# A change to a kernel

A Trainium2 kernel in raw Bass. Each change is traced through the code before it is run; then its result is given, and at the end why.

## The inputs

From the reference program:

~~~python
kernel_name = 'mk_adaln_ffn_d4_seqx_r8_fb1cd3'
~~~

The reference program's inputs, by name, type and shape:

~~~text
x: float32 [4, 256, 256]
fside_BxSxS_0: float32 [4, 256, 256]
cond_512: float32 [4, 64]
L0_cond_w: float32 [256]
L0_cond_u: float32 [256]
L0_ffn_w_gate: float32 [1024, 256]
L0_ffn_w_up: float32 [1024, 256]
L0_ffn_w_down: float32 [256, 1024]
L1_cond_w: float32 [256]
L1_cond_u: float32 [256]
L1_ffn_rw1: float32 [256, 128]
L1_ffn_rw2: float32 [128, 8]
L1_ffn_w1: float32 [8, 256, 1024]
L1_ffn_b1: float32 [8, 1024]
L1_ffn_w2: float32 [8, 1024, 256]
L1_ffn_b2: float32 [8, 256]
L2_cond_w: float32 [256]
L2_cond_u: float32 [256]
L2_ffn_wq_gate: int32 [704, 256]
L2_ffn_s_gate: float32 [704]
L2_ffn_wq_up: int32 [704, 256]
L2_ffn_s_up: float32 [704]
L2_ffn_wq_down: int32 [256, 704]
L2_ffn_s_down: float32 [256]
L3_cond_w: float32 [256]
L3_cond_u: float32 [256]
L3_ffn_ln_w: float32 [256]
L3_ffn_ln_b: float32 [256]
L3_ffn_W1: float32 [1024, 256]
L3_ffn_b1: float32 [1024]
L3_ffn_W2: float32 [256, 1024]
L3_ffn_b2: float32 [256]
~~~

## The kernel

This version passes the check below. Parts that the changes do not touch are left out, as marked.

~~~python
from contextlib import ExitStack
import concourse.bass as bass
from concourse import mybir
P = 128
ALU = mybir.AluOpType
ACT = mybir.ActivationFunctionType
F32 = mybir.dt.float32
F32R = mybir.dt.float32r
BF16 = mybir.dt.bfloat16
I32 = mybir.dt.int32
I16 = mybir.dt.int16
U32 = mybir.dt.uint32
AX = mybir.AxisListType
MAGIC = 1.5 * 2.0 ** 23
def bass_adaln_ffn_stack(nc: bass.Bass, A, out: bass.AP):
    B, S, C = A["x_bsc"].shape[0], 256, 256
    NT = B * S
    T = NT // P
    KC = C // P
# ... lines 20 to 22 left out
    E = A["moe_w1"].shape[0]
# ... lines 24 to 29 left out
    NB = C // 32
    RING = 3
    TILES = (2 * NT + E) // P + E
    with ExitStack() as ctx:
        def sb(name, shape, dt=F32):
            return ctx.enter_context(nc.sbuf_tensor(name, shape, dt))
        def sem(name):
            return ctx.enter_context(nc.semaphore(name))
        x = sb("x", [P, T, C])
        with nc.sbuf_tensor("y2r", [P, 2, 2, KC, 256], F32R) as y2r:
            pass
        v = sb("v", [P, KC, NT])
        with nc.sbuf_tensor("qgu", [P, 2, KC, HQ], F32R) as qgu:
            pass
        ek = sb("ek", [P, KC, NT])
        ekv = sb("ekv", [P, KC, NT])
        g = sb("g", [P, 2, KC, NT])
        y1 = sb("y1", [P, T, C])
        scr = sb("scr", [P, 7360])
        nf, nb, df, db, gv = (scr[:, i * NT:(i + 1) * NT] for i in range(5))
        decay = scr[:, 5 * NT:6 * NT + 1]
        template = scr[:, 6 * NT + 8:7 * NT + 9]
        ratio = sb("ratio", [P, 2, KC, NT])
        yT = sb("yT", [P, KC, NT])
# ... lines 54 to 59 left out
        identf = sb("identf", [P, P])
        identb = sb("identb", [P, P], BF16)
        pick = sb("pick", [P, P], BF16)
        onesf = sb("onesf", [P, P])
# ... lines 64 to 81 left out
        decay0 = [decay, big[:, 9216:9216 + NT + 1], decay, decay]
        silu0 = big[:, 15360:16384].rearrange("p (b n) -> p b n", b=2)
        W2_AT = KC * HI
        EW = W2_AT + IC * C
        hT = [yT[:, k].rearrange("p (c t) -> p c t", c=IC) for k in range(2)]
        W1_AT = RING * EW + NT
# ... lines 88 to 90 left out
        gcT = big[0:2 * E, RING * EW:RING * EW + NT]
        yr = [y1[:], g[:, 0].rearrange("p k (a c) -> p (k a) c", c=C)]
        qgu_i = scr[:, 0:3072].bitcast(I32).rearrange("p (m k h) -> p m k h", m=2, k=KC)
# ... lines 94 to 96 left out
        brf = scr[:, 5120:6400]
        lnb = scr[:, 6400:6656]
        br = scr[:, 6656:7296].bitcast(BF16)
        G = T // 2
# ... lines 101 to 127 left out
        wscale = small[:, 62:65]
        rw1 = sb("rw1", [P, KC, P])
        rw2 = sb("rw2", [P, E])
        cb = sb("cb", [2 * E, C])
        xg = sb("xg", [P, 3, C])
        ygT = sb("ygT", [P, 2, KC, P])
        nident = ygT[:, 0, 0]
        yo = sb("yo", [P, 2, C])
        squares0 = [xg[:, j // 2].bitcast(BF16)[:, (j % 2) * C:(j % 2 + 1) * C] for j in range(6)] + \
                   [yo[:, 0].bitcast(BF16)[:, j * C:(j + 1) * C] for j in range(2)]
# ... lines 138 to 144 stand in the diff
        mask = small[:, 320:448].rearrange("p (t k e) -> p t k e", t=T, k=2)
        nmask = small[:, 448:576].rearrange("p (t k e) -> p t k e", t=T, k=2)
        top = small[:, 576:592].rearrange("p (k t) -> p k t", k=2)
        idx = small[:, 592:608].rearrange("p (k t) -> p k t", k=2)
        act_e = small[:, 608:624].rearrange("p (k e) -> p k e", k=2)
        iota_e = small[:, 624:632]
        iota99 = small[:, 632:640]
        rmax = small[:, 640:648]
        rsum = small[:, 648:656]
        gc = small[:, 656:784].rearrange("p (t m e) -> p t m e", t=T, m=2)
        tmp64 = small[:, 784:848].rearrange("p (t e) -> p t e", t=T)
# ... lines 156 to 162 stand in the diff
        slot_of = sb("slot_of", [P, 3, 2 * T])
        in_slot = yT[:, 0].bitcast(BF16).rearrange("p (n q) -> p n q", n=2 * T)
        in_tile = yT[:, 1, 0:T * TILES].bitcast(BF16).rearrange("p (n j) -> p n j", n=2 * T)
# ... lines 166 to 171 stand in the diff
        tbase = small[:, 88:96]
        iota_t = sb("iota_t", [P, TILES])
        tcmp = sb("tcmp", [P, TILES, E])
        ex3 = small[:, 864:1120].rearrange("p (k n) -> p k n", k=4)
# ... lines 176 to 191 stand in the diff
            stat_sq stat_max stat_tok pow_ready scale_ready q_magic q_tr qT_ready gu_ready
            silu_ready z_ready sq2 amax2 rms2_in rms2_pow scale2 q2_magic q2_tr q2T_ready
            down_ready x_l0 sig1 yT_ready rh_ready rh_gelu logits lg_shift lg_exp masks_ready             gate_ready gcT_tr gcT_ready ps1_ready ps2_ready bias_ready l1_done             w3q w3t w3_copy l2_int xt2_tr sig2 y2_ready y2h_ready y2T_ready gu2_ready silu2_ready h2_ready down2 x_l2             r3_tr r3_copy sig3 y3_ready var3 pow3 hq3 hq3_tr hq3T u3_ready a3_ready g3_ready q3_ready
            q3_tr q3T_ready d3_ready ob_ready x_done stored w3_copy2 r3_copy2 bias_added br_ready b1_ready ld_b1 b1_turned b1s_ready w1_ready y1_stored a_ready b_ready rows_ps rows_ready ek_free zero_row""".split()
# ... lines 196 to 202 stand in the diff
            turns += [(p, c) for c in range(HC2)]
            if p == 0:
                turns += ["x1", "x2"]
            elif p + 2 < G:
                turns += [f"x{p + 2}"]
        bias_banks = (3, 4, 5, 7)
        def bank_of(turn):
            return ps[turns.index(turn) % 3]
        def freed(turn):
            n = turns.index(turn) - 3
# ... lines 213 to 216 left out
        def tile_cols(i):
            return slice(i * P, (i + 1) * P)
        def down_bank(i):
            return ps[4][:, 0:C] if i == T - 1 else ps[2][:, (i % 2) * C:(i % 2 + 1) * C]
# ... lines 221 to 224 left out
        def transpose_w3(pe, te):
            pe.wait_ge(s["w3q"], 2)
            for b in range(4):
                bank = ps[b][:].bitcast(BF16)
                for j in range(8):
                    if b < 2:
                        src = w3q[:, 0, j * C + b * P:j * C + (b + 1) * P]
# ... lines 232 to 237 left out
        def _(sp):
            sp.dma_start(cond[:], A["cond"].unsqueeze(0).to_broadcast([P, B, A["cond"].shape[1]])).then_inc(s["ld_small"], 16)
            sp.dma_start(wu[:], A["wu_cols"]).then_inc(s["ld_small"], 16)
            kT = A["kT"].rearrange("(k p) t -> p k t", p=P)
            sp.dma_start(v[:, 0], kT[:, 0]).then_inc(s["ld_v"], 16)
            sp.dma_start(v[:, 1], kT[:, 1]).then_inc(s["ld_v1"], 16)
            for m, n in enumerate(("gateT", "upT")):
                sp.dma_start(wgu[:, m], A[n].rearrange("(k p) h -> p k h", p=P)).then_inc(s["ld_wgu"], 16)
            sp.dma_start(wd, A["downT"].rearrange("(c p) n -> p c n", p=P)).then_inc(s["ld_wd"], 16)
            sp.dma_start(x[:], A["x_bsc"].rearrange("b (s p) c -> p (b s) c", p=P)).then_inc(s["ld_x"], 16)
            sp.dma_start(rw1[:], A["rw1"].rearrange("(k p) n -> p k n", p=P)).then_inc(s["ld_router"], 16)
            sp.dma_start(rw2[:], A["rw2"]).then_inc(s["ld_router"], 16)
            sp.dma_start(cb[E:2 * E, :], A["moe_b2"]).then_inc(s["ld_b2"], 16)
            sp.dma_start(sgu, A["s_gu"]).then_inc(s["ld_sgu"], 16)
            sp.wait_ge(s["zeroed"], 1)
            sp.dma_start(Y1[0:1, :], zeros[0:1, :]).then_inc(s["zero_row"], 16)
            sp.wait_ge(s["x_l0"], T)
            sp.dma_start(b1r, A["moe_b1"]).then_inc(s["ld_b1"], 16)
            for e in range(E):
                if e == RING:
                    sp.wait_ge(s["table_ready"], 1)
                if e >= RING:
                    last = sp.value_load(table[0:1, 2 * TILES + e - RING:2 * TILES + e - RING + 1], min_val=1, max_val=TILES)
                    sp.wait_ge(s["ps2_ready"], last)
                at = (e % RING) * EW
                sp.dma_start(big[:, at:at + W2_AT].rearrange("p (k i) -> p k i", k=KC),
                             A["moe_w1"][e].rearrange("(k p) i -> p k i", p=P)).then_inc(s["ld_w"], 16)
# ... lines 265 to 270 stand in the diff
                sp.dma_start(out_v[:, i], x[:, i]).then_inc(s["stored"], 16)
            sp.wait_ge(s["stored"], 16 * T)
        @block.gpsimd
        def _(pool):
            gp = nc.gpsimd
            steps = [0]
            def link(ins):
                steps[0] += 1
                ins.then_inc(s["pool_step"], 1)
                pool.wait_ge(s["pool_step"], steps[0])
            gp.memset(zeros[:], 0.0).then_inc(s["zeroed"], 1)
            gp.memset(tri[:], 1.0)
            gp.memset(reset, 1.0)
            gp.memset(identf[:], 0.0)
            gp.memset(nident, 0.0)
            gp.memset(onesf[:], 1.0)
            gp.memset(magic[:, 0:1], MAGIC)
            gp.memset(magic[:, 1:2], -MAGIC)
            gp.memset(pexp, -0.5)
            for w in (decay0[0], decay0[1], template):
                gp.memset(w[:, 0:NT + 1:S], 0.0)
            link(gp.iota(cand[:, 0, :].bitcast(I32), pattern=[[1, E]], base=0, channel_multiplier=0))
            gp.tensor_copy(iota_e, cand[:, 0, :].bitcast(I32))
            link(gp.iota(crow_i[:].bitcast(I32), pattern=[[0, 1]], base=0, channel_multiplier=1))
            gp.tensor_copy(iota_p[:, 0:1], crow_i[:].bitcast(I32))
            link(gp.iota(rowi[:, 0:1].bitcast(I32), pattern=[[0, 1]], base=1, channel_multiplier=1))
# ... lines 297 to 303 stand in the diff
            gp.affine_select(out=tri[:], in_=tri[:], compare_op=ALU.is_gt, fill=0.0, base=0,
                             pattern=[[1, P]], channel_multiplier=-1)
            gp.memset(reset.rearrange("p (e t) -> p e t", t=T)[:, :, 0:1], 0.0).then_inc(s["iota_done"], 1)
            link(gp.affine_select(out=identf[:], in_=identf[:], compare_op=ALU.not_equal, fill=1.0, base=0,
                                  pattern=[[-1, P]], channel_multiplier=1))
            gp.affine_select(out=nident, in_=nident, compare_op=ALU.not_equal, fill=-1.0, base=0,
                             pattern=[[-1, P]], channel_multiplier=1)
            gp.tensor_copy(identb[:], identf[:]).then_inc(s["consts"], 1)
            def power(i, src_sem, n, dst, src, dst_sem):
                pool.wait_ge(src_sem, n)
                gp.tensor_tensor(dst, src, pexp[:, 0:dst.shape[1]], ALU.pow).then_inc(dst_sem, 1)
            power(0, s["stat_tok"], 1, r_, ss, s["pow_ready"])
            for q in range(T // 2):
                power(q, s["rms2_in"], q + 1, r_[:, 2 * q:2 * q + 2], ss[:, 2 * q:2 * q + 2], s["rms2_pow"])
            for b in range(T // 2):
                pool.wait_ge(s["y1_ready"], b + 1)
                gp.dma_start(Y1[1 + 2 * b * P:1 + (2 * b + 2) * P, :].rearrange("(t p) c -> p t c", p=P),
                             y1[:, 2 * b:2 * b + 2]).then_inc(s["y1_stored"], 16)
# ... lines 322 to 356 stand in the diff
        def _(act):
            sc = nc.scalar
            steps = [0]
            def link(ins):
                steps[0] += 1
                ins.then_inc(s["act_step"], 1)
                act.wait_ge(s["act_step"], steps[0])
            act.wait_ge(s["ld_small"], 32)
            link(sc.activation(ew[:], wu[:, 0], ACT.Exp))
            link(sc.activation(ew[:], ew[:], ACT.Exp, scale=-1.0))
# ... lines 367 to 486 left out
            for h in range(2):
                for k in range(KC):
                    act.wait_ge(s["y1_tr"], 2 * h + k + 1)
# ... lines 490 to 500 left out
            def copy_w1(j):
                at = act.value_load(table[0:1, j:j + 1], min_val=0, max_val=(RING - 1) * EW)
                landed = act.value_load(table[0:1, TILES + j:TILES + j + 1], min_val=32, max_val=32 * E)
                act.wait_ge(s["ld_w"], landed)
                if j >= 3:
                    act.wait_ge(s["ps1_ready"], 2 * (j - 3) + 2)
                elif j == 2:
                    act.wait_ge(s["y1_stored"], 16 * (T // 2))
                sc.activation(w1c[j % 3], big[:, bass.ds(at, W2_AT)], ACT.Copy).then_inc(s["w1_ready"], 1)
            act.wait_ge(s["table_ready"], 1)
# ... lines 511 to 513 left out
            def copy_xT(j):
                act.wait_ge(s["xt_ready"], j + 1)
                if j >= 2:
                    act.wait_ge(s["ps1_ready"], 2 * (j - 1))
                sc.activation(ygT[:, j % 2].rearrange("p k t -> p (k t)"), ps[0][:, 0:C], ACT.Copy).then_inc(s["xt_copy"], 1)
            def gelu_tile(j):
                if j >= 2:
                    act.wait_ge(s["ps2_ready"], j - 1)
                for c in range(IC):
                    if c % 4 == 0:
                        act.wait_ge(s["ps1_ready"], 2 * j + c // 4 + 1)
                    ins = sc.activation(hT[j % 2][:, c], ps[1 + 2 * (j % 2) + c // 4][:, (c % 4) * P:(c % 4 + 1) * P], ACT.Gelu,
                                        bias=b1s[:, c, j:j + 1])
                    if c % 4 == 3:
                        ins.then_inc(s["h1_ready"], 1)
            def store_yo(j):
                act.wait_ge(s["ps2_ready"], j + 1)
# ... lines 531 to 538 stand in the diff
            copy_w1(1)
            def load_w3():
                act.wait_ge(s["ek_free"], 1)
                act.dma_start(w3nat[0].rearrange("p (c k) -> p c k", c=HC3),
                              A["w3a"].rearrange("(p c) k -> p c k", c=HC3)).then_inc(s["ld_w3"], 16)
                act.dma_start(w3nat[1].rearrange("p (c k) -> p c k", c=KC),
                              A["w3b"].rearrange("(c p) k -> p c k", p=P)).then_inc(s["ld_w3"], 16)
            def load_l2():
                for m, n in enumerate(("q_gateT", "q_upT")):
                    act.dma_start(qgu_i[:, m], A[n].rearrange("(k p) h -> p k h", p=P)).then_inc(s["ld_l2"], 16)
                act.dma_start(qd.bitcast(I32), A["q_downT"].rearrange("(c p) n -> p c n", p=P)).then_inc(s["ld_l2"], 16)
            def load_rows():
                act.wait_ge(s["ratio_ready"], 4)
                for dst, n in ((sdrow, "s_down"), (lnw, "ln_w"), (lnb, "ln_b"), (brf[:, 0:H3], "b3a"), (brf[:, H3:H3 + C], "b3b")):
                    act.dma_start(dst, A[n].unsqueeze(0).to_broadcast([P, A[n].shape[0]])).then_inc(s["ld_l3rows"], 16)
            for j in range(TILES):
                if j == 15:
                    load_w3()
                elif j == 17:
                    load_rows()
                elif j == 18:
# ... lines 560 to 619 left out
            def copy_ob(i):
# ... lines 621 to 623 left out
                sc.activation(ob[i % 2], ps[7][:, 0:C], ACT.Copy).then_inc(s["ob_ready"], 1)
            act.wait_ge(s["ld_sgu"], 16)
# ... lines 626 to 628 left out
            for p in range(G + 2):
                if 1 <= p <= G:
                    sigmoid_l3(p - 1)
                if p >= 1 and p + 1 < G:
# ... lines 633 to 635 left out
                if p < G:
# ... lines 637 to 639 left out
                if p < G:
# ... lines 641 to 643 left out
                if p >= 1 and p + 1 < G:
                    head_y2(p + 1)
                if p < G:
# ... lines 647 to 651 left out
                if 1 <= p <= G:
# ... lines 653 to 657 left out
                if 1 <= p <= G:
# ... lines 659 to 661 left out
        def _(dve):
            ve = nc.vector
            steps = [0]
            def link(ins):
                steps[0] += 1
                ins.then_inc(s["dve_step"], 1)
                dve.wait_ge(s["dve_step"], steps[0])
# ... lines 669 to 671 left out
            dve.wait_ge(s["ld_small"], 32)
            link(ve.tensor_reduce(tf[:, 0], cond[:], AX.X, ALU.add))
            ve.tensor_scalar(tf[:, 0], tf[:, 0], -1.0, 80.0, ALU.mult, ALU.min).then_inc(s["tf_sum"], 1)
            dve.wait_ge(s["ld_v"], 16)
# ... lines 676 to 686 left out
            def sweep(n, of_den, back=None):
# ... lines 688 to 699 left out
                if not back:
                    ve.tensor_tensor_scan(fwd, decay0[n][:, 0:NT], src, 0.0, ALU.mult, ALU.add).then_inc(s["swept"], 1)
                if back is not False:
                    ve.tensor_tensor_scan(bwd[:, ::-1], decay0[n][:, NT:0:-1], src[:, ::-1], 0.0,
# ... lines 704 to 718 left out
            def newton(n):
# ... lines 720 to 722 left out
                link(ve.scalar_tensor_tensor(d, d, 2.0, r0[n], ALU.subtract, ALU.mult))
            def y0_of(n):
                d = dc[n]
                dve.wait_ge(s["num_ps"], n + 1)
                for h in range(2):
                    c = slice(h * 512, (h + 1) * 512)
# ... lines 729 to 734 left out
            def rt1_of(n, b, src):
                c = slice((n % KC) * P, (n % KC + 1) * P)
                return ve.scalar_tensor_tensor(rt1[:, 2 * b:2 * b + 2, c], dc[n % 2][:, b * 256:(b + 1) * 256].rearrange("p (t c) -> p t c", t=2),
                                               tf[:, 0, b:b + 1], src.rearrange("p (t c) -> p t c", t=2), ALU.mult, ALU.mult)
            def late_ratio(n):
# ... lines 740 to 742 left out
                ve.tensor_tensor_scan(df, decay[:, 0:NT], ek[:, k], 0.0, ALU.mult, ALU.add)
                ve.tensor_tensor_scan(db[:, ::-1], decay[:, NT:0:-1], ek[:, k, ::-1], 0.0, ALU.mult, ALU.add)
                ve.tensor_tensor_scan(num, decay[:, 0:NT], ekv[:, k], 0.0, ALU.mult, ALU.add)
                ve.tensor_tensor_scan(nb[:, ::-1], decay[:, NT:0:-1], ekv[:, k, ::-1], 0.0, ALU.mult, ALU.add)
                dve.wait_ge(s["euk_ready"], n + 1)
                link(ve.tensor_tensor(gk, gk, ek[:, k], ALU.subtract))
# ... lines 749 to 759 left out
                for b in range(B):
                    c = slice(b * S, (b + 1) * S)
                    ins = ve.scalar_tensor_tensor(num[:, c], df[:, c], tf[:, 3, b:b + 1], num[:, c], ALU.mult, ALU.mult)
                ins.then_inc(s["ratio_ready"], 1)
                dve.wait_ge(s["ratio_ready"], n - 3)
# ... lines 765 to 771 left out
            link(ve.tensor_scalar(wmean, ps[7][:, 0:3], 1.0 / (C * H0), 1e-5, ALU.mult, ALU.max))
# ... lines 773 to 785 left out
            for h in range(2):
                ve.tensor_reduce(amax[:, 4 * h:4 * h + 4], y0t[:, 4 * h:4 * h + 4], AX.X, ALU.max,
# ... lines 788 to 791 left out
            ve.tensor_scalar(ss, ss, 1.0 / C, 1e-6, ALU.mult, ALU.add).then_inc(s["stat_tok"], 1)
# ... lines 793 to 801 left out
            int8_scale(slice(0, T), 1)
# ... lines 803 to 805 left out
            def q0T_of(q):
                dve.wait_ge(s["q_tr"], q + 1)
                ve.tensor_scalar(q0T[:, :, q * 256:(q + 1) * 256],
                                 ps[4 + (q + 2) % 4][:].rearrange("p (k t) -> p k t", k=KC), MAGIC, None,
                                 ALU.subtract).then_inc(s["qT_ready"], 1)
# ... lines 811 to 818 left out
            def amax_z(i):
                dve.wait_ge(s["z_ready"], 2 * i + 2)
                ve.tensor_reduce(amax[:, i:i + 1], z[:, i % 4], AX.X, ALU.max,
# ... lines 822 to 836 left out
            link(ve.scalar_tensor_tensor(dc[0], dc[0], 2.0, r0[2], ALU.subtract, ALU.mult))
            dve.wait_ge(s["ld_x"], 16)
            for p in range(T // 2):
                a, b = 2 * p, 2 * p + 1
                c = slice(a, a + 2)
# ... lines 842 to 855 left out
                elif p == 2:
# ... lines 857 to 861 left out
                elif p <= 2:
# ... lines 863 to 869 left out
                elif p == 1:
# ... lines 871 to 878 left out
            for b in range(T // 2):
# ... lines 880 to 882 left out
                elif b == 2:
# ... lines 884 to 886 left out
                ve.tensor_tensor(yb, yb, rt1[:, 2 * b:2 * b + 2], ALU.mult).then_inc(s["y1_ready"], 1)
# ... lines 888 to 893 left out
            link(ve.tensor_reduce(rmax, l_ps, AX.X, ALU.max))
            ve.tensor_tensor(lg, l_ps, rmax.unsqueeze(2).to_broadcast([P, T, E]), ALU.subtract).then_inc(s["lg_shift"], 1)
            dve.wait_ge(s["lg_exp"], 1)
            link(ve.tensor_reduce(rsum, pr, AX.X, ALU.add))
# ... lines 898 to 901 left out
            for k in range(2):
                link(ve.tensor_reduce(top[:, k], pr, AX.X, ALU.max))
                link(ve.tensor_tensor(cand, pr, top[:, k].unsqueeze(2).to_broadcast([P, T, E]), ALU.is_equal))
                link(ve.scalar_tensor_tensor(cand, cand, -99.0, io_99, ALU.mult, ALU.add))
                link(ve.tensor_reduce(idx[:, k], cand, AX.X, ALU.min))
# ... lines 907 to 911 left out
            dve.wait_ge(s["cum_ready"], 1)
            cum_ps, tot_ps = ps[3][:, 0:T * E], ps[3][:, T * E:2 * T * E]
            link(ve.tensor_tensor_scan(incl, reset, tot_ps, 0.0, ALU.mult, ALU.add))
            link(ve.tensor_tensor(offs, incl, tot_ps, ALU.subtract))
            link(ve.tensor_tensor(offs, offs, cum_ps, ALU.add))
            link(ve.tensor_scalar(nti, incl.rearrange("p (e t) -> p e t", t=T)[:, :, T - 1], 1.0 / P, 0.5 + 1.0 / 512, ALU.mult, ALU.add))
            link(ve.tensor_scalar(nti, nti, MAGIC, MAGIC, ALU.add, ALU.subtract))
            link(ve.tensor_tensor_scan(tend, onesf[:, 0:E], nti, 0.0, ALU.mult, ALU.add))
            link(ve.tensor_tensor(tbase, tend, nti, ALU.subtract))
            link(ve.tensor_scalar(tbase, tbase, float(P), None, ALU.mult))
            link(ve.scalar_tensor_tensor(slot, offs, 1.0, tbase.unsqueeze(2).to_broadcast([P, E, T]), ALU.add, ALU.add))
# ... lines 923 to 929 stand in the diff
            ve.scalar_tensor_tensor(slot_of[:, 1], slot_of[:, 0], -float(P), flat, ALU.mult, ALU.add)
            link(ve.tensor_tensor(in_tile, iota_t[:].unsqueeze(1).to_broadcast([P, 2 * T, TILES]),
                                  slot_of[:, 0].unsqueeze(2).to_broadcast([P, 2 * T, TILES]), ALU.is_equal))
            ve.tensor_tensor(holds[:, :, 0], in_tile, iota_i[:].rearrange("p k t -> p (k t)").unsqueeze(2).to_broadcast([P, 2 * T, TILES]), ALU.mult)
            ve.tensor_scalar(holds[:, :, 1], in_tile, iota_p[:, 1:2], None, ALU.mult).then_inc(s["b_ready"], 1)
            for k in range(2):
                c = slice(k * T, (k + 1) * T)
                ve.tensor_tensor(in_slot[:, c], iota_r[:].unsqueeze(1).to_broadcast([P, T, P]),
                                 slot_of[:, 1, c].unsqueeze(2).to_broadcast([P, T, P]), ALU.is_equal).then_inc(s["a_ready"], 1)
            link(ve.tensor_tensor(tcmp[:], iota_t[:].unsqueeze(2).to_broadcast([P, TILES, E]),
                                  tend.unsqueeze(1).to_broadcast([P, TILES, E]), ALU.is_ge))
            link(ve.tensor_reduce(te_[:, 0], tcmp[:], AX.X, ALU.add))
            link(ve.tensor_scalar(te_[:, 0], te_[:, 0], float(E - 1), None, ALU.min))
            link(ve.tensor_scalar(te_[:, 1], te_[:, 0], float(RING), -float(RING), ALU.is_ge, ALU.mult))
            link(ve.tensor_scalar(te_[:, 2], te_[:, 0], 2.0 * RING, -float(RING), ALU.is_ge, ALU.mult))
            link(ve.tensor_tensor(te_[:, 1], te_[:, 1], te_[:, 2], ALU.add))
            link(ve.tensor_tensor(te_[:, 1], te_[:, 1], te_[:, 0], ALU.add))
            ve.tensor_scalar(table[:, 0:TILES], te_[:, 1], float(EW), None, ALU.mult)
            ve.tensor_scalar(table[:, TILES:2 * TILES], te_[:, 0], 32.0, 32.0, ALU.mult, ALU.add)
            ve.tensor_scalar(of_tile[:], te_[:, 0], iota_p[:, 0:1], None, ALU.is_equal)
            ve.tensor_copy(table[:, 2 * TILES:], tend).then_inc(s["table_ready"], 1)
# ... lines 951 to 960 stand in the diff
            link(ve.tensor_tensor(gate, gate, tmp64, ALU.add))
            link(ve.tensor_reduce(act_e, ps[7][:, 0:2 * T * E].rearrange("p (t k e) -> p k e t", t=T, k=2), AX.X, ALU.add))
            link(ve.tensor_scalar(act_e, act_e, 1.0, None, ALU.min))
            for k in range(2):
                link(ve.tensor_tensor(nmask[:, :, k], nmask[:, :, k], act_e[:, k].unsqueeze(1).to_broadcast([P, T, E]), ALU.mult))
                link(ve.tensor_tensor(nmask[:, :, k], nmask[:, :, k], top[:, k].unsqueeze(2).to_broadcast([P, T, E]), ALU.mult))
            link(ve.tensor_tensor(coef, nmask[:, :, 0], nmask[:, :, 1], ALU.add))
            ve.tensor_tensor(gate, gate, coef, ALU.add).then_inc(s["gate_ready"], 1)
            def block_scales(n=64, ex3=ex3):
                link(ve.tensor_scalar(ex3[:, 0, 0:n].bitcast(I32), ex3[:, 0, 0:n].bitcast(I32), 0x7F800000, None, ALU.bitwise_and))
# ... lines 971 to 975 left out
            dve.wait_ge(s["ld_w3"], 32)
            for m in range(2):
                w3v = w3nat[m].rearrange("p (n j) -> p n j", j=32)
                half = ex_w[m][:, 1].unsqueeze(2).to_broadcast([P, 64, 32])
                link(ve.tensor_reduce(ex_w[m][:, 0], w3v, AX.X, ALU.max, apply_absolute_value=True))
# ... lines 981 to 983 left out
                ve.tensor_tensor(w3q[:, m].rearrange("p (n j) -> p n j", j=32), w3v, half, ALU.subtract).then_inc(s["w3q"], 1)
            dve.wait_ge(s["ld_l2"], 48)
            dve.wait_ge(s["w3q"], 2)
            ve.tensor_scalar(qgu[:], qgu_i, 128.0, None, ALU.subtract)
            dve.wait_ge(s["ld_l3rows"], 16 * 5)
            ve.scalar_tensor_tensor(qd, qd.bitcast(I32), 128.0, sdrow.unsqueeze(1).to_broadcast([P, HC2, C]),
                                    ALU.subtract, ALU.mult).then_inc(s["l2_int"], 1)
            for b in range(2):
                dve.wait_ge(s["w3t"], b + 1)
                ve.tensor_copy(w3T[:, 0, b * 1024:(b + 1) * 1024], ps[b][:].bitcast(BF16)).then_inc(s["w3_copy"], 1)
            for b in range(2):
                dve.wait_ge(s["r3_tr"], b + 1)
                ve.tensor_copy(r3t[:, 2 * b:2 * b + 2].rearrange("p t c -> p (t c)"), ps[4 + b][:]).then_inc(s["r3_copy"], 1)
            dve.wait_ge(s["br_ready"], 1)
            ve.tensor_copy(b1t.rearrange("p (r i) -> p r i", r=HC3),
                           br[:, 0:H3].rearrange("p (i r) -> p r i", r=HC3)).then_inc(s["b1_ready"], 1)
            def pair(w, p):
                return w[:, 2 * p:2 * p + 2].rearrange("p t c -> p (t c)")
            def combine(p):
# ... lines 1003 to 1009 stand in the diff
            def scale_y2(p):
                dve.wait_ge(s["sig2"], p + 1)
                c = slice(256 * p, 256 * (p + 1))
                ve.tensor_tensor(yT[:, :, c], yT[:, :, c], ratio[:, 0, :, c], ALU.mult).then_inc(s["y2_ready"], 1)
            def rest_y2(p):
                dve.wait_ge(s["y2h_ready"], p + 1)
                c = slice(256 * p, 256 * (p + 1))
                if p >= 2:
                    dve.wait_ge(s["gu2_ready"], HC2 * (p - 1))
                ve.tensor_tensor(y2r[:, p % 2, 1], yT[:, :, c], y2r[:, p % 2, 0].bitcast(F32), ALU.subtract).then_inc(s["y2T_ready"], 1)
# ... lines 1020 to 1043 left out
            def norm_apply(p):
                for t in range(2):
                    ins = ve.scalar_tensor_tensor(xh[:, t], res[:, 2 * p + t], mv3[:, 2 * p + t, 0:1], lnw, ALU.subtract, ALU.mult)
# ... lines 1047 to 1051 left out
            def norm_scales(p):
                hb3 = hb.rearrange("p t (n j) -> p (t n) j", j=32)
                link(ve.tensor_reduce(ex3[:, 0, 0:16], hb3, AX.X, ALU.max, apply_absolute_value=True))
                link(block_scales(16))
            def norm_quant(p):
# ... lines 1057 to 1062 left out
                ve.tensor_tensor(hq[p % 2].rearrange("p t (n j) -> p (t n) j", j=32), xh3,
                                 ex3[:, 1, 0:16].unsqueeze(2).to_broadcast([P, 16, 32]), ALU.subtract).then_inc(s["hq3"], 1)
# ... lines 1065 to 1068 left out
            def gelu_scales(i):
                dve.wait_ge(s["g3_ready"], i + 1)
                top3 = ex3[:, 0, 0:32]
                link(ve.tensor_reduce(top3, gl3[i % 2].rearrange("p (r n q) -> p n r q", r=HC3, q=4), AX.XY, ALU.max, apply_absolute_value=True))
                link(ve.tensor_scalar(top3.bitcast(I32), top3.bitcast(I32), 0x7F800000, None, ALU.bitwise_and))
                link(ve.tensor_scalar(top3, top3, 2.0 ** -120, None, ALU.max))
                bits = top3.bitcast(I32).unsqueeze(2).to_broadcast(by_block)
                ve.tensor_scalar(inverse.bitcast(I16).rearrange("p (n q) -> p n q", q=4), bits, -1.0 / 65536, 260.0 * 128, ALU.mult, ALU.add)
                link(ve.tensor_scalar(unit.bitcast(I16).rearrange("p (n q) -> p n q", q=4), bits, 1.0 / 65536, -6.0 * 128, ALU.mult, ALU.add))
            def gelu_quant(i):
# ... lines 1079 to 1082 left out
                link(ve.tensor_scalar(t, t, MAGIC, MAGIC, ALU.add, ALU.subtract))
# ... lines 1084 to 1094 left out
            dve.wait_ge(s["ld_sgu"], 16)
# ... lines 1096 to 1098 left out
            for p in range(G + 2):
                if 1 <= p <= G:
                    add_l2(p - 1)
                if 3 <= p <= G:
                    finish_tile(2 * p - 5)
                if 1 <= p <= G:
                    norm_stats(p - 1)
                if p >= 1 and p + 1 < G:
                    scale_y2(p + 1)
                if p < G:
# ... lines 1109 to 1111 left out
                if 1 <= p <= G:
                    norm_apply(p - 1)
                if p < G:
                    gate_l2(p, 1)
                if 1 <= p <= G:
                    norm_scales(p - 1)
                if p < G:
                    gate_l2(p, 2)
                if p >= 1 and p + 1 < G:
                    rest_y2(p + 1)
                if 1 <= p <= G:
                    norm_quant(p - 1)
                if p < G:
                    gate_l2(p, 3)
                if 2 <= p <= G:
# ... lines 1127 to 1129 left out
                if p < G:
# ... lines 1131 to 1134 left out
                if 1 <= p <= G:
# ... lines 1136 to 1140 left out
                if p + 2 < G:
# ... lines 1142 to 1145 left out
        def _(pe):
            te = nc.tensor
            def add_up(bank, n, part, of_den, tiles):
# ... lines 1149 to 1151 left out
                if part == 0:
                    pe.wait_ge(s["ek_ready" if of_den else "ekv_ready"], k + 1)
                elif part == 1:
                    pe.wait_ge(s["euk_ready" if of_den else "gv0_ready"], n + 1)
                else:
                    pe.wait_ge(s["swept"], 4 * n + (part - 1) + (0 if of_den else 2))
                src, unit = ((minus, nident), (plus, identf[:]), (fwd, identf[:]), (bwd, identf[:]))[part]
                for i in tiles:
                    at = i - tiles[0]
                    ins = te.matmul(ps[bank + at // 4][:, (at % 4) * P:(at % 4 + 1) * P], src[:, tile_cols(i)], unit,
                                    start=(part == 0 and at % 4 == 0), stop=(part == 3 and at % 4 == 3))
                if part == 3:
                    ins.then_inc(s["den_ps" if of_den else "num_ps"], 1)
            def add_all(bank, n, of_den, tiles=tuple(range(T))):
                for part in range(4):
                    add_up(bank, n, part, of_den, tiles)
# ... lines 1168 to 1171 left out
            te.matmul(ps[7][:, 0:3], onesf[:], wsum, start=True, stop=True).then_inc(s["wabs_sum"], 1)
# ... lines 1173 to 1178 left out
            for part in range(3):
                add_up(2, 2, part, False, tuple(range(T)))
# ... lines 1181 to 1190 left out
            def turn_y0(q):
                for i in (2 * q, 2 * q + 1):
                    pe.wait_ge(s["q_magic"], i + 1)
                    for k in range(KC):
                        ins = te.transpose(ps[4 + (q + 2) % 4][:, k * 256 + (i % 2) * P:k * 256 + (i % 2 + 1) * P],
                                           y0t[:, i, k * P:(k + 1) * P], identf[:])
                ins.then_inc(s["q_tr"], 1)
            def turn(i):
                pe.wait_ge(s["q2_magic"], i + 1)
                for h in range(2):
                    if i >= 1:
                        pe.wait_ge(s["q2T_ready"], 2 * i - 1 + h)
                    for c in range(4):
                        ins = te.transpose(ps[h][:, c * P:(c + 1) * P], z[:, i % 4, (4 * h + c) * P:(4 * h + c + 1) * P], identf[:])
# ... lines 1205 to 1225 left out
            for p in range(1, T // 2):
# ... lines 1227 to 1233 left out
                elif p == 2:
# ... lines 1235 to 1258 left out
            def ratio_to_tokens(l, bank, dst_sem):
                for i in range(T):
                    for k in range(KC):
                        ins = te.transpose(ps[bank + i // 2][:, (i % 2) * C + k * P:(i % 2) * C + (k + 1) * P],
                                           ratio[:, l % 2, k, tile_cols(i)], identf[:])
# ... lines 1264 to 1266 left out
            for h in range(2):
                pe.wait_ge(s["y1_ready"], 2 * h + 2)
                for k in range(KC):
                    for i in range(4):
                        ins = te.transpose(ps[4 + 2 * h + k][:, i * P:(i + 1) * P], y1[:, 4 * h + i, k * P:(k + 1) * P], identf[:])
                    ins.then_inc(s["y1_tr"], 1)
# ... lines 1273 to 1283 left out
            te.matmul(ps[3][:, T * E:2 * T * E], onesf[:], msum, start=True, stop=True)
            te.matmul(ps[7][:, 0:2 * T * E], onesf[:], small[:, 320:448], start=True, stop=True).then_inc(s["cum_ready"], 1)
# ... lines 1286 to 1291 left out
            def turn_gates(h):
# ... lines 1293 to 1295 left out
                else:
                    pe.wait_ge(s["rows_ready"], 1)
                for i in range(4):
                    ins = te.transpose(ps[6][0:2 * E, i * P:(i + 1) * P], gc[:, 4 * h + i].rearrange("p m e -> p (m e)"), identf[:])
                ins.then_inc(s["gcT_tr"], 1)
            def x_transpose(j):
                pe.wait_ge(ld_xg[j % 3], 16 * (j // 3 + 1))
                if j >= 1:
                    pe.wait_ge(s["xt_copy"], j)
                for k in range(KC):
                    ins = te.transpose(ps[0][:, k * P:(k + 1) * P], xg[:, j % 3, k * P:(k + 1) * P], identf[:])
                ins.then_inc(s["xt_ready"], 1)
            def down_tile(j, at):
                pe.wait_ge(s["h1_ready"], 2 * j + 2)
                if j >= 2:
                    pe.wait_ge(s["yo_ready"], j - 1)
                for c in range(IC):
                    ins = te.matmul(ps[5 + 2 * (j % 2)][:, 0:C], hT[j % 2][:, c], big[:, bass.ds(at + (W2_AT + c * C), C)],
                                    start=(c == 0), stop=(c == IC - 1))
                ins.then_inc(s["ps2_ready"], 1)
            pe.wait_ge(s["table_ready"], 1)
# ... lines 1317 to 1322 left out
            for j in range(TILES):
                at = pe.value_load(table[0:1, j:j + 1], min_val=0, max_val=(RING - 1) * EW)
                pe.wait_ge(s["w1_ready"], j + 1)
                pe.wait_ge(s["xt_copy"], j + 1)
                if j >= 2:
                    pe.wait_ge(s["h1_ready"], 2 * (j - 1))
                for c in range(IC):
# ... lines 1330 to 1332 left out
                    if c % 4 == 3:
                        ins.then_inc(s["ps1_ready"], 1)
# ... lines 1335 to 1340 left out
                before = at
            down_tile(TILES - 1, before)
            transpose_w3(pe, te)
            pe.wait_ge(s["ratio_ready"], 4)
            pe.wait_ge(s["yo_ready"], TILES)
# ... lines 1346 to 1350 left out
            pe.wait_ge(s["ld_b2"], 16)
            pe.wait_ge(s["ld_cb"], 16)
            pe.wait_ge(s["gcT_ready"], 2)
            for i in range(T):
                ins = te.matmul(ps[bias_banks[i // 2]][:, (i % 2) * C:(i % 2 + 1) * C], gcT[:, tile_cols(i)], cb[:], start=True, stop=True)
                if i % 2:
                    ins.then_inc(s["bias_ready"], 1)
            def x_to_channels(p):
# ... lines 1359 to 1362 left out
                for k in range(KC):
                    for t in range(2):
                        ins = te.transpose(bank_of(f"x{p}")[:, k * 256 + t * P:k * 256 + (t + 1) * P],
                                           x[:, 2 * p + t, k * P:(k + 1) * P], identf[:])
                ins.then_inc(s["xt2_tr"], 1)
            def gate_up_l2(p, c):
# ... lines 1369 to 1372 left out
                for part in range(2):
                    if c == 0:
                        pe.wait_ge(s["y2T_ready" if part else "y2h_ready"], p + 1)
                    for m in range(2):
                        for k in range(KC):
                            ins = te.matmul(bank_of((p, c))[:, m * 256:(m + 1) * 256], qgu[:, m, k, c * P:(c + 1) * P],
                                            y2r[:, p % 2, part, k], start=(part == 0 and m == 0 and k == 0),
                                            stop=(part == 1 and m == 1 and k == KC - 1))
                ins.then_inc(s["gu2_ready"], 1)
            def down_l2(p, t):
# ... lines 1383 to 1385 left out
                for c in range(HC2):
                    ins = te.matmul(ps[3][:, t * C:(t + 1) * C], h2T[p % 2][:, c, t * P:(t + 1) * P], qd[:, c],
# ... lines 1388 to 1399 left out
            def up_l3(i):
                pe.wait_ge(s["hq3T"], i // 2 + 1)
                for h in range(2):
                    if i >= 1:
                        pe.wait_ge(s["a3_ready"], 2 * i - 1 + h)
                    elif h == 0:
# ... lines 1406 to 1409 left out
                    te.matmul(ps[4 + h][:], pick[:], b1t[:, h * 512:(h + 1) * 512], start=False, stop=True).then_inc(s["u3_ready"], 1)
# ... lines 1411 to 1419 left out
            def down_l3(i):
# ... lines 1421 to 1423 left out
                else:
                    pe.wait_ge(s["bias_added"], G)
                for c in range(HC3):
                    te.matmul(ps[7][:, 0:C], q3T[i % 2][:, c], w3T[:, 1, c * C:(c + 1) * C], start=(c == 0), stop=False)
                te.matmul(ps[7][:, 0:C], pick[:], br[:, H3:H3 + C], start=False, stop=True).then_inc(s["d3_ready"], 1)
            x_to_channels(0)
            pe.wait_ge(s["l2_int"], 1)
            for p in range(G + 2):
                if p >= 1 and p + 1 < G:
                    x_to_channels(p + 1)
                if p < G:
# ... lines 1435 to 1437 left out
                if p < G:
# ... lines 1439 to 1441 left out
                if p < G:
                    for c in range(2, HC2):
                        gate_up_l2(p, c)
                if 1 <= p <= G:
# ... lines 1446 to 1449 left out
                if p < G:
# ... lines 1451 to 1453 left out
                if 1 <= p <= G:
                    up_l3(2 * p - 1)
                if p < G:
# ... lines 1457 to 1459 left out
def kernel(**inputs):
# ... lines 1461 to 1464 left out
    B, S, C = a["x"].shape
# ... lines 1466 to 1470 left out
    arrays = {
        "x_bsc": a["x"],
        "xT": a["x"].reshape(B * S, C).T,
        "kT": a["fside_BxSxS_0"].reshape(B * S, C).T,
# ... lines 1475 to 1499 left out
    A = {n[3:]: nc.dram_tensor(n, w.shape, mybir.dt.from_np(w.dtype), kind="ExternalInput").ap()
         for n, w in arrays.items()}
    out = nc.dram_tensor("out_x", (B, S, C), F32, kind="ExternalOutput").ap()
# ... lines 1503 to 1505 left out
~~~

## The check

Each version is built for the chip and then run in the instruction-level simulator with its race detector on. The run must end, and the outputs must be finite and agree with the reference within bounds. A version can fail by a data race, a semaphore race, a deadlock, NaN or inf, wrong values, a read of memory that it has not written, or a refusal by the build. The simulator fills memory that was never written with NaN and refuses most reads of bytes that still belong to an earlier tile. The race detector takes semaphore waits and drains, with what follows from them, as order. Queue order serves between TensorE's matmuls and transposes, except in the row-tile case below; on another engine it does not order a compute instruction's write after an earlier compute instruction's read, whatever the distance. It also counts as data races, when nothing orders them, two engines on one PSUM bank and 32-partition quadrant, reads included; two matmuls from different row tiles of one tiling mode into one bank and quadrant; and two Pool instructions in which different Q7 cores both read or both write the same 16 partitions, the cores being counted from each operand's start partition. A wait on an engine's compute instruction covers its earlier compute instructions. Most reads of SBUF or PSUM bytes last written under another tensor's name are refused, padding included.

## Change 1, to the kernel above

~~~diff
--- before.py
+++ after.py
@@ -138,7 +138,7 @@
         zeros = sb("zeros", [P, C])
         tri = sb("tri", [P, P])
         Y1 = nc.dram_tensor("token_rows", (1 + NT, C), F32, kind="Internal").ap()
-        YG = nc.dram_tensor("slot_outputs", (TILES * P, C), F32, kind="Internal").ap()
+        YT = nc.dram_tensor("choice_rows", (1 + 2 * NT + E, C), F32, kind="Internal").ap()
         lg = small[:, 128:192].rearrange("p (t e) -> p t e", t=T)
         pr = small[:, 192:256].rearrange("p (t e) -> p t e", t=T)
         cand = small[:, 256:320].rearrange("p (t e) -> p t e", t=T)
@@ -156,7 +156,6 @@
         rt = sb("rt", [P, 6, T * E])
         msum, incl, offs, slot, reset, ctiles = (rt[:, i] for i in range(6))
         posf = small[:, 96:112].rearrange("p (k t) -> p k t", k=2)
-        posi = sb("posi", [P, 2, T], U32)
         iota_p = sb("iota_p", [P, 2])
         iota_r = sb("iota_r", [P, P], BF16)
         iota_i = sb("iota_i", [P, 2, T], BF16)
@@ -166,6 +165,8 @@
         holds = yT[:, 1, 256:256 + T * 2 * TILES].bitcast(BF16).rearrange("p (n m j) -> p n m j", n=2 * T, m=2)
         rowf = sb("rowf", [P, 2, TILES])
         rowi = sb("rowi", [P, TILES], U32)
+        rowo = sb("rowo", [P, TILES], U32)
+        row_c = sb("row_c", [P, 3, TILES])
         of_tile = sb("of_tile", [P, TILES])
         nti = small[:, 72:80]
         tend = small[:, 80:88]
@@ -176,16 +177,14 @@
         ex_w = [ex3, tcmp[:].rearrange("p t e -> p (t e)").rearrange("p (k n) -> p k n", k=3)]
         te_ = sb("te_", [P, 3, TILES])
         table = sb("table", [P, 2 * TILES + E], I32)
-        crow = sb("crow", [P, E])
-        crow_f = sb("crow_f", [P, 1])
         crow_i = sb("crow_i", [P, 1], U32)
         sgu = small[:, 848:860].rearrange("p (m c) -> p m c", m=2)
         st3 = small[:, 1120:1168].rearrange("p (t s) -> p t s", t=T)
         mv3 = small[:, 1168:1184].rearrange("p (t s) -> p t s", t=T)
         pexp = small[:, 1184:1192]
         hrT = db
-        NAMES = """zeroed ld_sgu ld_v ld_small ld_w ld_w3 ld_cb y1_ready y1_tr cum_ready pos_ready
-            table_ready crow_ready xt_ready xt_copy h1_ready ld_b2
+        NAMES = """zeroed ld_sgu ld_v ld_small ld_w ld_w3 ld_cb y1_ready y1_tr cum_ready
+            table_ready rowo_ready xt_ready xt_copy h1_ready ld_b2
             yo_ready ld_v1 ld_wgu ld_wd ld_x ld_router ld_l2 ld_l3rows consts iota_done
             act_step dve_step pool_step tf_sum tf_ready tf2_ready decay_ready sx_ready ek_raw ek_ready ekv_ready clamped euk_ready
             ratio_ready gv0_ready swept den_ps num_ps dc_ready n3_taken r0_ready num_used wabs wabs_sum wscale_ready w_ternary y0_ready
@@ -196,7 +195,7 @@
         s = {n: sem(n) for n in NAMES}
         ld_xg = [sem(f"ld_xg_{i}") for i in range(3)]
         yg_stored = [sem(f"yg_stored_{i}") for i in range(2)]
-        ld_yr = [sem(f"ld_yr_{i}") for i in range(T)]
+        ld_yr = [sem(f"ld_yr_{p}") for p in range(G)]
         block = ctx.enter_context(nc.Block())
         turns = ["x0"]
         for p in range(G):
@@ -265,6 +264,15 @@
                 sp.dma_start(big[:, at + W2_AT:at + EW].rearrange("p (c n) -> p c n", c=IC),
                              A["moe_w2"][e].rearrange("(c p) n -> p c n", p=P)).then_inc(s["ld_w"], 16)
                 sp.wait_ge(s["ld_w"], 32 * (e + 1))
+            for b in range(2):
+                sp.wait_ge(yg_stored[b], 16 * (TILES // 2))
+            sp.dma_start(cb[0:E, :], YT[1 + 2 * NT:1 + 2 * NT + E, :]).then_inc(s["ld_cb"], 16)
+            sp.wait_ge(s["ratio_ready"], 4)
+            sp.wait_ge(s["ps1_ready"], 2 * TILES)
+            for p in range(G):
+                for k in range(2):
+                    at = 1 + k * NT + 2 * p * P
+                    sp.dma_start(yr[k][:, 2 * p:2 * p + 2], YT[at:at + 2 * P, :].rearrange("(t p) c -> p t c", p=P)).then_inc(ld_yr[p], 16)
             out_v = out.rearrange("b (s p) c -> p (b s) c", p=P)
             for i in range(T):
                 sp.wait_ge(s["x_done"], i + 1)
@@ -297,7 +305,7 @@
             gp.tensor_copy(iota_p[:, 1:2], rowi[:, 0:1].bitcast(I32))
             link(gp.iota(xg[:, 0, 0:P].bitcast(I32), pattern=[[1, P]], base=0, channel_multiplier=0))
             gp.tensor_copy(iota_r[:], xg[:, 0, 0:P].bitcast(I32))
-            link(gp.iota(xg[:, 1, 0:2 * T].bitcast(I32), pattern=[[0, 2], [1, T]], base=0, channel_multiplier=0))
+            link(gp.iota(xg[:, 1, 0:2 * T].bitcast(I32), pattern=[[1, 2 * T]], base=0, channel_multiplier=0))
             gp.tensor_copy(iota_i[:], xg[:, 1, 0:2 * T].bitcast(I32).rearrange("p (k t) -> p k t", k=2))
             link(gp.iota(table[:, 0:TILES], pattern=[[1, TILES]], base=0, channel_multiplier=0))
             gp.tensor_copy(iota_t[:], table[:, 0:TILES])
@@ -322,35 +330,39 @@
             pool.wait_ge(s["y1_stored"], 16 * (T // 2))
             pool.wait_ge(s["zero_row"], 16)
             pool.wait_ge(s["rows_ready"], 1)
-            for j in range(TILES):
-                if j >= 3:
-                    pool.wait_ge(s["xt_ready"], j - 2)
-                gp.indirect_dma_start(out=xg[:, j % 3], out_offset=None, in_=Y1,
-                                      in_offset=bass.IndirectOffsetOnAxis(ap=rowi[:, j:j + 1], axis=0)).then_inc(ld_xg[j % 3], 16)
-            for j in range(3):
-                pool.wait_ge(ld_xg[j], 16 * (TILES // 3))
-            link(gp.memset(pick[:], 0.0))
-            for row in (0, 64, 96):
-                link(gp.memset(pick[row:row + 1, :], 1.0))
-            pool.wait_ge(s["ld_l3rows"], 16 * 5)
-            link(gp.tensor_copy(br, brf))
-            link(gp.tensor_tensor(brf[64:P], brf[64:P], br[64:P], ALU.subtract))
-            link(gp.tensor_copy(br[64:P], brf[64:P]))
-            link(gp.tensor_tensor(brf[96:P], brf[96:P], br[96:P], ALU.subtract))
-            gp.tensor_copy(br[96:P], brf[96:P]).then_inc(s["br_ready"], 1)
-            pool.wait_ge(s["br_ready"], 1)
-            for b in range(2):
-                pool.wait_ge(yg_stored[b], 16 * (TILES // 2))
-            pool.wait_ge(s["crow_ready"], 1)
-            pool.wait_ge(s["pos_ready"], 1)
-            pool.wait_ge(s["ratio_ready"], 4)
-            gp.indirect_dma_start(out=cb[0:E, :], out_offset=None, in_=YG,
-                                  in_offset=bass.IndirectOffsetOnAxis(ap=crow_i[0:E, :], axis=0)).then_inc(s["ld_cb"], 16)
-            for i in range(T):
-                for k in range(2):
-                    gp.indirect_dma_start(out=yr[k][:, i], out_offset=None, in_=YG,
-                                          in_offset=bass.IndirectOffsetOnAxis(ap=posi[:, k, i:i + 1], axis=0))\
-                      .then_inc(ld_yr[i], 16)
+            def bias_term(n):
+                if n == 0:
+                    link(gp.memset(pick[:], 0.0))
+                    for row in (0, 64, 96):
+                        link(gp.memset(pick[row:row + 1, :], 1.0))
+                    pool.wait_ge(s["ld_l3rows"], 16 * 5)
+                    link(gp.tensor_copy(br, brf))
+                elif n == 4:
+                    gp.tensor_copy(br[96:P], brf[96:P]).then_inc(s["br_ready"], 1)
+                elif n == 2:
+                    link(gp.tensor_copy(br[64:P], brf[64:P]))
+                else:
+                    part = slice(64, P) if n == 1 else slice(96, P)
+                    link(gp.tensor_tensor(brf[part], brf[part], br[part], ALU.subtract))
+            for j in range(TILES + 5):
+                if j < TILES:
+                    if j >= 3:
+                        pool.wait_ge(s["xt_ready"], j - 2)
+                    gp.indirect_dma_start(out=xg[:, j % 3], out_offset=None, in_=Y1,
+                                          in_offset=bass.IndirectOffsetOnAxis(ap=rowi[:, j:j + 1], axis=0)).then_inc(ld_xg[j % 3], 16)
+                if j == 5:
+                    pool.wait_ge(s["rowo_ready"], 1)
+                if j >= 6:
+                    pool.wait_ge(yg_stored[(j - 6) % 2], 16 * ((j - 6) // 2 + 1))
+                if j >= TILES:
+                    if j == TILES:
+                        for b in range(3):
+                            pool.wait_ge(ld_xg[b], 16 * (TILES // 3))
+                    bias_term(j - TILES)
+                if j >= 5:
+                    pool.wait_ge(s["yo_ready"], j - 4)
+                    gp.indirect_dma_start(out=YT, out_offset=bass.IndirectOffsetOnAxis(ap=rowo[:, j - 5:j - 4], axis=0),
+                                          in_=yo[:, (j - 5) % 2], in_offset=None).then_inc(yg_stored[(j - 5) % 2], 16)
             for p in range(G):
                 power(p, s["var3"], p + 1, r_[:, 2 * p:2 * p + 2], ss[:, 2 * p:2 * p + 2], s["pow3"])
         @block.scalar
@@ -531,8 +543,6 @@
                 if j >= 2:
                     act.wait_ge(yg_stored[j % 2], 16 * (j // 2))
                 sc.activation(yo[:, j % 2], ps[5 + 2 * (j % 2)][:, 0:C], ACT.Copy).then_inc(s["yo_ready"], 1)
-                act.wait_ge(s["yo_ready"], j + 1)
-                act.dma_start(YG[j * P:(j + 1) * P, :], yo[:, j % 2]).then_inc(yg_stored[j % 2], 16)
             sc.preload_act_table(ACT.Gelu)
             act.wait_ge(s["b1s_ready"], 1)
             copy_xT(0)
@@ -923,7 +933,6 @@
             for k in range(2):
                 link(ve.tensor_tensor(tmp64, mask[:, :, k], slot.rearrange("p (e t) -> p t e", t=T), ALU.mult))
                 link(ve.tensor_reduce(posf[:, k], tmp64, AX.X, ALU.add))
-            ve.tensor_copy(posi[:], posf).then_inc(s["pos_ready"], 1)
             flat = posf.rearrange("p k t -> p (k t)")
             link(ve.tensor_scalar(slot_of[:, 0], flat, 1.0 / P, -0.5 + 1.0 / 256, ALU.mult, ALU.add))
             link(ve.tensor_scalar(slot_of[:, 0], slot_of[:, 0], MAGIC, MAGIC, ALU.add, ALU.subtract))
@@ -951,10 +960,13 @@
             dve.wait_ge(s["rows_ps"], 1)
             link(ve.tensor_copy(rowf[:, 0], ps[6][:, TILES:2 * TILES]))
             link(ve.scalar_tensor_tensor(rowf[:, 1], ps[6][:, 0:TILES], float(P), rowf[:, 0], ALU.mult, ALU.add))
-            ve.tensor_copy(rowi[:], rowf[:, 1]).then_inc(s["rows_ready"], 1)
-            link(ve.tensor_tensor(crow[:], tbase, identf[:, 0:E], ALU.mult))
-            link(ve.tensor_reduce(crow_f[:], crow[:], AX.X, ALU.add))
-            ve.tensor_copy(crow_i[:], crow_f[:]).then_inc(s["crow_ready"], 1)
+            link(ve.tensor_scalar(rowf[:, 0], rowf[:, 1], NT + 0.5, -float(NT), ALU.is_gt, ALU.mult))
+            ve.tensor_tensor(rowi[:], rowf[:, 0], rowf[:, 1], ALU.add).then_inc(s["rows_ready"], 1)
+            ve.tensor_copy(row_c[:, 0, 0:1], onesf[:, 0:1])
+            ve.tensor_tensor(row_c[:, 0, 1:TILES], te_[:, 0, 1:TILES], te_[:, 0, 0:TILES - 1], ALU.subtract)
+            link(ve.tensor_scalar(row_c[:, 1], te_[:, 0], 1.0 + 2 * NT, identf[:, 0:1], ALU.add, ALU.mult))
+            link(ve.tensor_tensor(row_c[:, 2], row_c[:, 0], row_c[:, 1], ALU.mult))
+            ve.tensor_tensor(rowo[:], row_c[:, 2], rowf[:, 1], ALU.add).then_inc(s["rowo_ready"], 1)
             gate, coef = gc[:, :, 1], gc[:, :, 0]
             ve.tensor_tensor(gate, mask[:, :, 0], top[:, 0].unsqueeze(2).to_broadcast([P, T, E]), ALU.mult)
             link(ve.tensor_tensor(tmp64, mask[:, :, 1], top[:, 1].unsqueeze(2).to_broadcast([P, T, E]), ALU.mult))
@@ -1003,7 +1015,7 @@
                 dve.wait_ge(s["bias_ready"], p + 1)
                 ve.tensor_tensor(pair(x, p), pair(x, p), ps[bias_banks[p]][:], ALU.add).then_inc(s["bias_added"], 1)
                 for i in (2 * p, 2 * p + 1):
-                    dve.wait_ge(ld_yr[i], 32)
+                    dve.wait_ge(ld_yr[p], 32)
                     dve.wait_ge(s["bias_added"], p + 1)
                     link(ve.scalar_tensor_tensor(x[:, i], yr[0][:, i], top[:, 0, i:i + 1], x[:, i], ALU.mult, ALU.add))
                     ve.scalar_tensor_tensor(x[:, i], yr[1][:, i], top[:, 1, i:i + 1], x[:, i], ALU.mult, ALU.add).then_inc(s["l1_done"], 1)
~~~

### Trace

1. Hunks, in order.
   - DRAM YG becomes YT, with 1+2·NT+E rows.
   - posi, crow and crow_f go; rowo and row_c come.
   - pos_ready and crow_ready go; rowo_ready comes; ld_yr shrinks from T to G.
   - SP gains the cb load and eight loads into yr.
   - iota_i becomes 0..2T-1.
   - Pool's gathers, bias work and new scatters share one loop, and the indirect gathers from YG go.
   - store_yo loses its own DMA and wait.
   - DVE drops the posi copy and builds rowi and rowo.
   - combine waits on ld_yr[p].

2. Constants. T·E = 64 and x holds T = 8 tiles, so E = 8, NT = 1024, G = 4. TILES = 2056//128 + 8 = 24, with 12 scatters per parity and 8 gathers per xg slot. YT has 2057 rows. The tensors' own sizes grow by 96 + 288 − 64 − 32 − 4 = 284 bytes per partition; the total cannot be formed from the printed lines.

3. iota_i holds n = k·8+t, at most 15, exact in BF16. `rowf[:, 1]` = 128·n + (p+1), so choice k of token t·128+p gives 1 + 1024k + 128t + p: 1..2048, and 0 for an empty slot. Do the gathers still read the token row? `NT + 0.5, -float(NT), ALU.is_gt, ALU.mult` gives −1024 above 1024.5; row 1025 becomes 1, 2048 becomes 1024, 0 stays 0. All lie inside Y1's 1025 rows. The overwrite of `rowf[:, 0]` follows a linked reader, and rowi follows a link on that overwrite.

4. Is rowo right for the constant rows? `slot` adds 1 to offs, so slot 0 of each expert's first tile is empty and sits on partition 0. An expert with no tokens has nti = round(0.502) = 1, so each expert owns at least one tile and te_[j] − te_[j−1] is 0 or 1. Column 0 is 1 from onesf. Tail tiles are clamped to 7, difference 0. row_c[:,1] = (te + 2049)·identf[:,0], nonzero on partition 0 only. There rowo = 2049+e, maximum 2056, in bounds. Elsewhere it equals rowf[:,1]. The two unlinked writes of row_c[:,0] precede the linked write of row_c[:,1], whose wait covers them. The final add waits on row_c[:,2].

5. Are the operands legal? tensor_tensor with fp32 inputs and a U32 output performs the conversion the former tensor_copy did; the Trainium skill describes VectorE arithmetic as fp32 internally. All values are below 2^24. The inputs are SBUF tensors starting at partition 0. The scalar pair is one immediate and one [P,1] fp32 pointer, which is a permitted mix.

6. Pool loop, first trips. j=0..2 gather freely; j=3 waits xt_ready 1 and j=4 waits 2. j=5 gathers tile 5, waits rowo_ready, then yo_ready 1 and scatters tile 0. j=6 gathers tile 6 after xt_ready 4, waits yg_stored[0] ≥ 16, then yo_ready 2, and scatters tile 1. rowo_ready comes shortly after rows_ready on DVE, with no foreign wait printed between.

7. Can the merged loop deadlock? Take ACT at store_yo(10): it needs yg_stored[0] ≥ 80, scatter 8, at Pool j=13. That trip first gathers 13, needing xt_ready 11, which is x_transpose(10). down_tile(10) follows tile 10's transpose, so it has happened. Scatter 8 needs yo_ready 9, already counted. Gathers lead scatters by five tiles, so PE finds xg filled for the next tiles. No cycle appears there.

8. The last trips: j=24 waits each ld_xg at 128, runs bias_term(0), then scatters tile 19. bias_term(0) waits ld_l3rows 80, issued by ACT at its j=17 after ratio_ready 4. By Pool's j=24, tile 18's scatter is already issued and store_yo can advance to about tile 20. ACT reaches 17 without Pool's bias work. DVE's br_ready wait comes long after its ratio work. bias_term(4) runs at j=28, followed by scatter 23. The bodies for n=0..4 reproduce copy, subtract 64.., copy, subtract 96.., copy, each dependent step linked. br_ready sits on the last copy, and no Pool write to br follows.

9. Is yo overwritten while a scatter reads it? store_yo(j) waits 16·(j//2) on its parity, for j=10 five increments: tiles 0, 2, 4, 6, 8. Can another increment satisfy it? Scatter 10 waits for yo_ready 11, after that wait. Scatter j+2 is issued at Pool j+7, after the wait for scatter j at j+6, so two scatters never share a semaphore in flight. The Trainium skill's warning about two DMAs sharing a semaphore is therefore met.

10. Many empty slots scatter to row 0, repeated inside one DMA and across DMAs. Across DMAs the wait `yg_stored[(j - 6) % 2]` puts each scatter after the previous one's full count. Inside one DMA, the skill says a repeated index leaves one writer's data. Row 0 is read by nobody: cb reads 2049..2056 and yr reads 1..2048. Each of those rows has one writer, so none stays unwritten.

11. SP's loads. `yg_stored[b], 16 * (TILES // 2)` is 192 on both, covering all 24 scatters. yr[0] is y1, whose store to Y1 Pool awaited before any scatter. yr[1] is g[:,0]; ratio_ready 4 stands as in the old Pool path. w1c's placement is left out, but `elif j == 2: act.wait_ge(s["y1_stored"]...` suggests an overlay; ps1_ready 48 ends all PE reads of w1c. at = 1 + 1024k + 256p, so p=3, k=1 gives 1793..2048. The `(t p) c` view puts token t·128+p on partition p, matching step 3. Each ld_yr[p] gets two increments of 16, and combine waits 32.

12. Removed waits. ACT's own yo_ready wait ordered only its DMA; Pool now waits yo_ready before reading yo. ACT's later compute overwrites in printed code have waits on PE counts. Old Pool waits pos_ready and crow_ready guarded posi and crow_i indices that no longer exist; crow_i survives only as an iota scratch. SP having moved to these loads delays only the output stores, which depend on combine anyway.

13. Weighing: the riskiest access is the scatter from yo against ACT's refill, closed by store_yo's yg_stored wait. Next is SP's overwrite of y1 and g, closed by yg_stored, ratio_ready and ps1_ready. No fault follows from the printed lines; the remaining doubt is the hidden overlays and the SBUF total. The forecast is a pass.

Verdict before the run: it passes the check (chance of passing: 83 in 100).

### Result

The version failed with a data race.

~~~text
RaceCondition: Serialization hazard (Pool instruction with Q7 core 0 reading SBUF partitions 96-111 then Pool instruction with Q7 core 6 reading SBUF partitions 96-111): the earlier instruction is Pool instruction #99 and engine Pool is only synchronized with Pool instructions through #97 when the current instruction issues; two Q7 cores both reading, or both writing, the same 16 SBUF partitions at the same time can corrupt data and hang the Pool engine (seen on trn2 hardware). Make the Pool engine wait for the earlier instruction's completion before it issues the current one.
Earlier instruction:
I-465 :  PL TensorCopy wait:S[yg_stored_0]>=192 out=[dt.bfloat16@scr_set+1426432:[[14720, 32], [1, 1280]]] in=[dt.float32@scr_set+711680:[[7360, 32], [1, 1280]]]  update:S[br_ready]++1
Current instruction:
I-469 :  PL DMACopy out=[dt.float32@choice_rows_set:[[256, 2057], [1, 256]]] in=[dt.float32@yo_set+256:[[512, 128], [1, 256]], dt.uint32@rowo_set+23:[[24, 128], [1, 1]], R[Pool_last_index_467]] queue=qPoolDynamic mode=Copy oob_is_err=True cce_op=AluOpType.bypass single_packet=False ant_dge_precooked=False  update:S[yg_stored_1]+=16
~~~

## Trying a fix

The earlier instruction, #99 (I-465), is the copy in `bias_term(4)`: its operand starts at partition 96, so Q7 core 0 reads partitions 96-111. The current one, I-469, is scatter 23 of the same trip, j = 28: it reads `rowo` column 23 from partition 0, so core 6 reads 96-111. The copy carries `yg_stored_0` >= 192, the wait for scatter 22. Between copy and scatter stands only `yo_ready` 24, an ACT count that says nothing of the copy; synchronization stops at #97. The change dropped `pool.wait_ge(s["br_ready"], 1)`, which formerly followed this copy. Pool must wait for the copy's completion before scatter 23, and `br_ready` already counts it. Terms 0 to 3 end in `link`, and each term follows the wait for the previous scatter, so no other printed term needs it.

~~~diff
--- before.py
+++ after.py
@@ -340,4 +340,5 @@
                 elif n == 4:
                     gp.tensor_copy(br[96:P], brf[96:P]).then_inc(s["br_ready"], 1)
+                    pool.wait_ge(s["br_ready"], 1)
                 elif n == 2:
                     link(gp.tensor_copy(br[64:P], brf[64:P]))
~~~

Pool now issues scatter 23 only after the copy that raises `br_ready` has finished, so core 0 and core 6 no longer read partitions 96-111 together. The wait follows its own increment in Pool's queue and needs no other engine, so it adds no deadlock, and no space is used. The later `power` calls start at partition 0, as the scatter does. The remaining risk is a fault first shown after scatter 23, in SP's loads or hidden overlays. A pass is likely. Chance of passing: 88 in 100.

The patched version passed the check.

The pass confirms that waiting for the copy before scatter 23 closes the race, and no later fault showed in the check; the patched version was not run on a chip. It is a cure: it gives up only the overlap of that copy with scatter 23. The same wait just before that scatter would also serve. The forecast's start partition for `power` rests partly on left-out lines, those that define `r_` and `ss`.

## Why change 1 failed

The check's rule decides: two Pool instructions in which different Q7 cores both read the same 16 partitions need a wait that covers the earlier one, or an explicit drain, between them, whatever tensors they touch. The cores are counted from each operand's start partition. Before the change, Pool waited on `br_ready` right after the copy, ahead of its indirect gathers from YG. The hazard is real on trn2, where it can corrupt data or hang the Pool engine.

The trace in hindsight. Step 8 reached the spot and closed it wrongly: "br_ready sits on the last copy, and no Pool write to br follows." It looked only for a later writer of br, although the check also names two Pool reads by different cores. Setting the start partition of `brf[96:P]` beside that of the scatter's index operand, `rowo[:, j - 5:j - 4]`, would have shown the conflict.

Its words "each dependent step linked" hold for n = 0 to 3 and pass over the last copy, which has no `link`. Step 12 listed removed waits but omitted `pool.wait_ge(s["br_ready"], 1)`, printed among the minus lines.

Step 9's "is therefore met" holds: scatter j+2 is issued after the wait for scatter j. Step 13's "No fault follows from the printed lines" is false: the copy, the scatter and the removed wait are all printed.

To carry over. When Pool work is moved among other Pool instructions, compare the start partitions of their operands. Where different Q7 cores would both read, or both write, the same 16 partitions, Pool must wait for the earlier instruction's completion before it issues the later one. Account for each removed wait, even one on a semaphore that Pool itself raises.
